# A change to a kernel

A Trainium2 kernel in raw Bass. Each change is traced through the code before it is run; then its result is given, and at the end why.

## The inputs

From the reference program:

~~~python
kernel_name = 'mk_gnn_preln_d2_gnn_r8_42a9e3'
~~~

The reference program's inputs, by name, type and shape:

~~~text
x: float32 [6250, 128]
src: int32 [106250]
dst: int32 [106250]
edge_attr_64: float32 [106250, 64]
edge_weight: float32 [106250]
L0_gnn_W: float32 [128, 128]
L0_gnn_b_lin: float32 [128]
L0_gnn_alpha: float32 [1, 4, 64]
L0_gnn_bias: float32 [128]
L1_gnn_We1: float32 [64, 128]
L1_gnn_be1: float32 [128]
L1_gnn_We2: float32 [128, 128]
L1_gnn_be2: float32 [128]
L1_gnn_Wt: float32 [1, 128]
L1_gnn_bt: float32 [128]
L1_gnn_Wn1: float32 [256, 128]
L1_gnn_bn1: float32 [128]
L1_gnn_Wn2: float32 [128, 128]
L1_gnn_bn2: float32 [128]
~~~

## The kernel

This version passes the check below. Parts that the changes do not touch are left out, as marked.

~~~python
from contextlib import ExitStack
import concourse.bass as bass
from concourse import mybir
from concourse.alu_op_type import AluOpType as ALU
P = 128
N = 6250
E = 106250
CH = 128
EC = 64
HEADS = 4
HC = CH // HEADS
SH = 2
NB = (N + P - 1) // P
NPAD = NB * P
UA = 3
UNITS_A = -(-NB // UA)
X_PARTS = [(0, 1), (1, 2), (2, 4), (4, 6), (6, 8), (8, 11), (11, 14), (14, UNITS_A)]
UB = 4
UNITS = -(-NB // UB)
TG = 4
GE = TG * P
RG = 8
HALF = RG // 2
GROUPS = -(-E // (GE * RG)) * RG
TILES = GROUPS * TG
ROUNDS = GROUPS // RG
EPAD = TILES * P
RT = RG * TG
ACCW = (N + P + P - 1) // P * P
BIG = 1.0e38
EPS = 1e-5
LCOL = 5
RW = CH + SH
FW = CH + HEADS
Q4 = P // TG
RING = 3 * RG
SPAN_SIZES = [HALF] + [RG] * (ROUNDS - 1) + [HALF]
SPANS = [(sum(SPAN_SIZES[:r]), z) for r, z in enumerate(SPAN_SIZES)]
TURNS = len(SPANS)
RAW_TURNS = 2
WCOL = 4 * SH * (RT + 2)
CARRY = WCOL + 2 * SH * (RT + 2)
# ... lines 43 to 51 stand in the diff
PROJ_SLOTS = 3
LINE_SLOTS = 3
ACT_BATCH = 16
ACT_TURNS = 4
ACT_ROUND = P // ACT_TURNS
ACT_TILES0 = [SPANS[r][0] * TG + 1 for r in range(ACT_TURNS + 2, TURNS, ACT_TURNS)]
SHORT = E // P
EMPTY = range(SHORT, TILES)
BATCH = 16
ENDS = [max(0, N - max(0, E - (g + 1) * GE)) // P if g < GROUPS - 1 else NB for g in range(GROUPS)]
FIRST_END = next(g for g in range(GROUPS) if ENDS[g] > 0)
PARTS = GROUPS - FIRST_END
CUTS = [0] + ENDS[FIRST_END:]
assert all(0 < y - x <= TG for x, y in zip(CUTS, CUTS[1:]))
LAST, CLOSE = TURNS - 1, TURNS - 2
STAGES = [0, SPANS[LAST][0] - FIRST_END, PARTS]
assert STAGES == [0, 9, 13] and SPANS[CLOSE][1] == RG
PART_SLOTS = 4
ACT_ROWS = 4
ACT_STEP = P // ACT_ROWS
ACT_TILES = [g * TG for g in range(ACT_STEP + 2, GROUPS, ACT_STEP)]
assert sum(SPAN_SIZES) == GROUPS and all(z % HALF == 0 for z in SPAN_SIZES)
def gnn_layers(nc, a, out, table1, table2, table3):
    fp32, bf16, i32 = mybir.dt.float32, mybir.dt.bfloat16, mybir.dt.int32
    ACT = mybir.ActivationFunctionType
    AX = mybir.AxisListType
    ds = bass.ds
    ctx = ExitStack()
    with ctx:
        ctx.enter_context(nc.allow_non_contiguous_dma(reason="columns of 128 numbers"))
        def sb(name, shape, dt=fp32, st=ctx):
            return st.enter_context(nc.sbuf_tensor(name, shape, dt))
        def sem(name):
            return ctx.enter_context(nc.semaphore(name))
        pair = [ctx.enter_context(nc.psum_tensor(f"pair{n}", [P, 2, 512], fp32)) for n in range(2)]
        upper = [ctx.enter_context(nc.psum_tensor(f"bank{n}", [P, 512], fp32)) for n in range(4, 8)]
        bank = [pair[n // 2][:, n % 2, :] for n in range(4)] + [b[:, :] for b in upper]
        both_sums = [pair[n][:, :, :] for n in range(2)]
        row_sums = [bank[0], bank[2]]
        stat_sums = [bank[1], bank[3]]
        x_rows = sb("x_rows", [P, NB, CH])
        feat = sb("feat", [P, NB, FW])
        logit = feat[:, :, CH:]
        acc2 = sb("acc2", [P, 2, ACCW])
        acc = acc2[:, 0, :]
        acc_w = acc2[:, 1, :]
        ident = sb("ident", [P, P])
        iota_row = sb("iota_row", [P, P])
        iota_col = sb("iota_col", [P, 1])
        iota_int = sb("iota_int", [P, P], i32)
        iota_cint = sb("iota_cint", [P, 1], i32)
        eps_col = sb("eps_col", [P, 1])
        dst_rel = sb("dst_rel", [P, TILES])
        dst_first = sb("dst_first", [1, TILES], i32)
        index = sb("index", [P, TILES], i32)
        onehot = sb("onehot", [P, 2, TG, P])
        count = sb("count", [P, NB])
        bn2_all = sb("bn2_all", [P, CH])
        wn2 = sb("wn2", [P, CH])
        x1_out = sem("x1_out")
        first_in, idx_in, dst_in, rel_done = (sem(n) for n in ("first_in", "idx_in", "dst_in", "rel_done"))
        with ExitStack() as st:
            rows0 = sb("rows0", [P, RING * TG, RW], st=st)
            spare = rows0[:, GROUPS % RING * TG:RING * TG, :].rearrange("p t c -> p (t c)")
            spare_after = GROUPS - GROUPS % RING
            sums_t, top, den = (spare[:, o * NB:(o + m) * NB].rearrange("p (b c) -> p b c", b=NB) for o, m in ((0, LCOL + SH), (8, HEADS), (12, HEADS)))
            parts = spare[:, 16 * NB:24 * NB].rearrange("p (k b c) -> p k b c", k=2, b=NB)
            part = spare[:, 24 * NB:24 * NB + PART_SLOTS * TG * CH].rearrange("p (k m c) -> p k m c", k=PART_SLOTS, c=CH)
            own_scale, sum_scale = parts[:, 1], parts[:, 0]
            rows_x = sb("rows_x", [P, LINE_SLOTS, RW], st=st)
            line_index = sb("line_index", [1, (len(LINE_TILES) + 1) * P], i32, st)
            bias_all = sb("bias_all", [P, CH], st=st)
            dst_int = sb("dst_int", [P, TILES], i32, st)
            act_index0 = dst_int[0:1, 0:len(ACT_TILES0) * P]
            first_all = sb("first_all", [P, TILES], i32, st)
            dn = sb("dn", [SH * (RT + 2) - 2, 2, P + 2], i32, st)
            line = sb("line", [SH * (RT + 2) - 2, P + 2], st=st)
            wide = [SH * (RT + 2) - 2, P]
            ends = sb("ends", wide, st=st)
            pen_f = sb("pen_f", wide, st=st)
            pen_b = sb("pen_b", wide, st=st)
            head_pen = sb("head_pen", wide, st=st)
            tail_pen = sb("tail_pen", wide, st=st)
            row_pen = sb("row_pen", [SH * (RT + 2) - 2, 2], st=st)
# ... lines 136 to 143 stand in the diff
            select = sb("select", [1, SH, P], st=st)
            select_w = sb("select_w", [1, SH, P], st=st)
            factor = sb("factor", [P, 1], st=st)
            factor_w = sb("factor_w", [P, 1], st=st)
            edge_w = sb("edge_w", [P, 2, RT, LCOL], st=st)
            sizes = sorted({z for _, z in SPANS})
            pens = {z: sb(f"pens{z}", [1, 2, SH * (z * TG + 2)], st=st) for z in sizes}
            edge_of = {z: sb(f"edge_of{z}", [1, 2, SH * (z * TG + 2)], st=st) for z in sizes}
            runs = {z: sb(f"runs{z}", [1, 2, SH * (z * TG + 2)], st=st) for z in sizes}
            lg_cols = {z: sb(f"lg_cols{z}", [P, SH * (z * TG + 2)], st=st) for z in sizes}
            normed = sb("normed", [P, 2, UA, CH], st=st)
            feats_t = sb("feats_t", [P, 2, UA * P], st=st)
            moments0 = sb("moments0", [P, WORK * UA, 6], st=st)
            mean_var0 = sb("mean_var0", [P, WORK * UA, 2], st=st)
            rows_w = moments0[:, :, :].rearrange("p m s -> p (m s)")[:, 0:2 * RW].rearrange("p (k c) -> p k c", k=2)
            std0 = sb("std0", [P, WORK * UA], st=st)
            rstd0 = sb("rstd0", [P, WORK * UA], st=st)
            shift0 = sb("shift0", [P, WORK * UA], st=st)
            w0 = sb("w0", [P, CH], st=st)
            w0_t = sb("w0_t", [P, CH], st=st)
# ... lines 164 to 170 stand in the diff
                sem(n) for n in ("w_in", "alpha_in", "blin_in", "const_set", "iota_done", "sel_done"))
            w_t, w_tc, blin_done, wa_done, wa_copied, ba_ready = (sem(n) for n in ("w_t", "w_tc", "blin_done", "wa_done", "wa_copied", "ba_ready"))
            moments_in, mean_done, std0_done, rstd_in, norm_done, normed_in, turned, copied, projected, rows_done, logits_in, table_out = (
                sem(n) for n in ("moments_in", "mean_done", "std0_done", "rstd_in", "norm_done", "normed_in", "turned", "copied", "projected", "rows_done",
                                 "logits_in", "table_out"))
            zero_done, w2_in, raw_idx_in, own_t, own_in = (sem(n) for n in ("zero_done", "w2_in", "raw_idx_in", "own_t", "own_in"))
            def starts(w):
                return min(w * UA, NB) if w < UNITS_A else (w - UNITS_A) * UA
            def size(w):
                return (NB - (UNITS_A - 1) * UA) if w == UNITS_A - 1 else UA
            def ahead(w):
                return sum(size(v) for v in range(w))
            def taken(w):
                s = slice(starts(w), starts(w) + size(w))
                return x_rows[:, s, :] if w < UNITS_A else rows0[:, s, 0:CH]
            def given(w):
                s = slice(starts(w), starts(w) + size(w))
                return feat[:, s, :] if w < UNITS_A else rows0[:, s, :]
            def width(w):
                return FW if w < UNITS_A else RW
            def kept(w):
                return slice(w * UA, w * UA + size(w))
            def product(w):
                return bank[4 + w % 3][:, 0:size(w) * width(w)].rearrange("p (m n) -> p m n", n=width(w))
            def converted(r):
                last = (SPANS[r][0] + SPANS[r][1]) * TG
                return UNITS_A + -(-last // UA)
            bias_in, biased, dn_used, set_done, sc = (
                sem(n) for n in ("bias_in", "biased", "dn_used", "set_done", "sc"))
            dn_in = [sem(f"dn_in{q}") for q in range(2)]
            (pen_ready, pen_turned, lg_kept, lg_turned, seg_ready, ends_turned, rows_ready, carry_turned, delta_ready, spread, shift_ready,
             top_ready, w_ready, w_turned, ew_ready, factor_done) = (
                sem(n) for n in ("pen_ready", "pen_turned", "lg_kept", "lg_turned", "seg_ready", "ends_turned", "rows_ready", "carry_turned",
                                 "delta_ready", "spread", "shift_ready", "top_ready", "w_ready", "w_turned", "ew_ready", "factor_done"))
            oh0, scaled0, agg0, acc0 = (sem(n) for n in ("oh0", "scaled0", "agg0", "acc0"))
            half_in = [sem(f"half_in{s}") for s in range(RING // HALF)]
            line_in = [sem(f"line_in{s}") for s in range(LINE_SLOTS)]
            line_index_in = sem("line_index_in")
            act_row_in = [sem(f"act_row_in{s}") for s in range(2)]
            act_index0_in = sem("act_index0_in")
            sw_t, b_chain, e_in, e_done, s_t, cb_ready, ca_ready, owned, own, sums_kept, parted, mixed, count_kept, tail_in = (
                sem(n) for n in ("sw_t", "b_chain", "e_in", "e_done", "s_t", "cb_ready", "ca_ready", "owned", "own", "sums_kept", "parted", "mixed",
                                 "count_kept", "tail_in"))
            def blocks_of(u):
                return slice(CUTS[u], CUTS[u + 1])
            def spread_of(u):
                return CUTS[u + 1] - CUTS[u]
            def heads(v):
                return v.rearrange("p b (h c) -> p b h c", c=HC)
            def per_head(v, u, n):
                return v[:, blocks_of(u), 0:n].unsqueeze(3).broadcast_to([P, spread_of(u), n, HC])
            def block_rows(b, u):
                return b[:, 0:spread_of(u) * P].rearrange("p (m c) -> p m c", c=CH)
            def stage(i):
                return slice(CUTS[STAGES[i]], CUTS[STAGES[i + 1]])
            def stage_of(u):
                return next(i for i in range(2) if u < STAGES[i + 1])
            turns_taken = ["t0", "t1", "t2", "t3", "t4", "t5", "t6", "t7", "t8", "s0", "s1", "s2", "s3", "t9", "t10", "t11", "t12",
                           "s4", "s5", "s6", "s7", "s8", "s9", "s10", "s11", "s12"]
            def stat_bank(u):
                return bank[6 + turns_taken.index(f"t{u}") % 2]
            def sum_bank(u):
                return bank[6 + turns_taken.index(f"s{u}") % 2]
            def tiles(r):
                return SPANS[r][1] * TG
            def pitch(r):
                return tiles(r) + 2
            def lines(r):
                return SH * pitch(r) - 2
            def groups(r):
                return range(SPANS[r][0], SPANS[r][0] + SPANS[r][1])
            def gathered_until(g):
                own = [n for n in range((g // HALF + 1) * HALF * TG) if n // TG % RING // HALF == g % RING // HALF and n not in LINE_TILES and n not in ACT_TILES0 and n not in EMPTY]
                return 16 * len(own)
            def line_total(j):
                return 16 * P * (j // LINE_SLOTS + 1)
            def row_of(n):
                if n in LINE_TILES:
                    return rows_x[:, LINE_TILES.index(n) % LINE_SLOTS, :]
                if n in ACT_TILES0:
                    return rows_w[:, ACT_TILES0.index(n) % 2, :]
                return rows0[:, n % (RING * TG), :]
            def ring_parts(r):
                n, end = SPANS[r][0] * TG, (SPANS[r][0] + SPANS[r][1]) * TG
                cuts = sorted({n, end, *(x for x in range(n, end) if x % (RING * TG) == 0), *(x + d for x in LINE_TILES + ACT_TILES0 for d in (0, 1) if n <= x + d < end)})
# ... lines 256 to 262 left out
            def first_sync(sp):
# ... lines 264 to 267 left out
                def halo(r):
                    at = sum(SH * pitch(q) for q in range(r))
                    sp.dma_start(dn[0:lines(r), r % 2, :], a["dst_halo"][at:at + lines(r), :]).then_inc(dn_in[r % 2], 16)
                regs = [sp.alloc_register(f"line{q}") for q in range(BATCH)]
                def line(j):
                    if j >= LINE_SLOTS:
                        sp.wait_ge(agg0, LINE_TILES[j - LINE_SLOTS] // TG + 1)
# ... lines 275 to 300 left out
                for j in range(len(LINE_TILES)):
                    line(j)
                sp.wait_ge(agg0, SHORT // TG - RING + 1)
                for o in range(0, E % P, BATCH):
                    fill = min(BATCH, E % P - o)
                    sp.load(regs[0:fill], line_index[0:1, len(LINE_TILES) * P + o:len(LINE_TILES) * P + o + fill])
# ... lines 307 to 313 left out
            def first_gpsimd(gp):
# ... lines 315 to 323 left out
                for n in range(RAW):
                    gp.indirect_dma_start(rows0[:, n, 0:CH], None, a["x"],
                                          bass.IndirectOffsetOnAxis(index[:, n:n + 1], 0)).then_inc(half_in[n // (TG * HALF)], 16)
                gp.wait_ge(idx_in, 16)
                gp.wait_ge(table_out, 16 * UNITS_A)
                for g in range(RAW // TG, GROUPS):
                    if g >= RING:
                        gp.wait_ge(agg0, g - RING + 1)
                    for n in range(g * TG, (g + 1) * TG):
                        if n not in LINE_TILES and n not in ACT_TILES0 and n not in EMPTY:
                            gp.indirect_dma_start(rows0[:, n % (RING * TG), :], None, table1,
                                                  bass.IndirectOffsetOnAxis(index[:, n:n + 1], 0)).then_inc(half_in[g % RING // HALF], 16)
# ... lines 336 to 339 left out
                def own_term(u):
                    gp.wait_ge(owned, u + 1)
                    gp.wait_ge(mixed, u + 1)
                    gp.tensor_tensor(x_rows[:, blocks_of(u), 0:SH * HC], x_rows[:, blocks_of(u), 0:SH * HC], feat[:, blocks_of(u), 0:SH * HC],
                                     ALU.add).then_inc(own, 1)
# ... lines 345 to 352 left out
            def first_vector(dve):
                regs = [dve.alloc_register(f"first0_{q}") for q in range(HALF * TG)]
# ... lines 355 to 370 left out
                def statistics(w):
# ... lines 372 to 374 left out
                    if w >= UNITS_A:
                        for s in range(starts(w) // (TG * HALF), (starts(w) + size(w) - 1) // (TG * HALF) + 1):
                            dve.wait_ge(half_in[s], 16 * TG * HALF)
# ... lines 378 to 388 left out
                def evacuate(w):
# ... lines 390 to 393 left out
                    dve.tensor_tensor(given(w), product(w), bias_ext[:, 0:width(w)].unsqueeze(1).broadcast_to([P, size(w), width(w)]),
                                      ALU.add).then_inc(rows_done, 1)
# ... lines 396 to 436 left out
                def scan_rows(r):
# ... lines 438 to 440 left out
                    note(dve.tensor_tensor_scan(fore[0:n, :], pen_f[0:n, :], bank[4][0:n, 0:P], -BIG, ALU.add, ALU.max))
                    settle()
                    dve.tensor_tensor_scan(seg_max[0:n, ::-1], pen_b[0:n, ::-1], fore[0:n, ::-1], -BIG, ALU.add, ALU.max).then_inc(seg_ready, 1)
                def scan_row_ends(r):
# ... lines 445 to 448 left out
                    dve.tensor_tensor_scan(runs[z][:, 0, :], pens[z][:, 0, :], edge_of[z][:, 0, :], -BIG, ALU.add, ALU.max).then_inc(rows_ready, 1)
                    dve.tensor_tensor_scan(runs[z][:, 1, ::-1], pens[z][:, 1, ::-1], edge_of[z][:, 1, ::-1], -BIG, ALU.add, ALU.max).then_inc(rows_ready, 1)
# ... lines 451 to 456 left out
                def full_maxima(r):
                    n = lines(r)
                    dve.wait_ge(carry_turned, r + 1)
                    note(dve.scalar_tensor_tensor(with_prev[0:n, :], head_pen[0:n, :], bank[5][0:n, CARRY:CARRY + 1], seg_max[0:n, :], ALU.add, ALU.max))
                    settle()
                    note(dve.scalar_tensor_tensor(top0[0:n, :], tail_pen[0:n, :], bank[5][0:n, CARRY + 1:CARRY + 2], with_prev[0:n, :], ALU.add, ALU.max))
                    settle()
                    dve.tensor_tensor(shifted[0:n, :], bank[4][0:n, 0:P], top0[0:n, :], ALU.subtract).then_inc(shift_ready, 1)
                    dve.tensor_tensor(weights[0:n, 1, :], top0[0:n, :], ends[0:n, :], ALU.mult).then_inc(top_ready, 1)
                def first_of(g):
                    dve.load(regs, dst_first[0:1, g * TG:(g + HALF) * TG])
                    return [dve.snap(v, min_val=0, max_val=N) for v in regs]
                def rescale(r, at):
                    dve.wait_ge(factor_done, 2 * (r + 1))
                    note(dve.tensor_scalar(acc[:, ds(at[0], 1)], acc[:, ds(at[0], 1)], factor[:, 0:1], None, ALU.mult))
                    note(dve.tensor_scalar(acc_w[:, ds(at[0], 1)], acc_w[:, ds(at[0], 1)], factor_w[:, 0:1], None, ALU.mult))
# ... lines 473 to 475 left out
                def add(n, v):
                    if n:
                        dve.wait_ge(acc0, n)
                    dve.tensor_tensor(acc2[:, :, ds(v, P)], acc2[:, :, ds(v, P)], both_sums[n // TG % 2][:, :, n % TG * P:(n % TG + 1) * P],
                                      ALU.add).then_inc(acc0, 1)
                def sum_group(g, at):
                    dve.wait_ge(agg0, g + 1)
                    for t in range(TG):
                        if g + 2 < GROUPS:
                            mask((g + 2) * TG + t)
                        add(g * TG + t, at[t])
# ... lines 487 to 505 left out
                at = first_of(0)
                dve.wait_ge(zero_done, 2 * ZERO_PARTS + 1)
                dve.wait_ge(own_in, UNITS_A)
                rescale(0, at)
# ... lines 510 to 514 left out
                def gather_stats(u):
                    dve.wait_ge(sw_t, u + 1)
                    dve.tensor_reduce(sums_t[:, blocks_of(u), 0:LCOL], block_rows(stat_bank(u), u).rearrange("p b (t c) -> p b c t", t=TG)[:, :, 0:LCOL, :],
                                      AX.X, ALU.add).then_inc(sums_kept, 1)
                def maxima_of(i):
                    s = stage(i)
                    dve.wait_ge(sums_kept, STAGES[i + 1])
                    link(dve.tensor_tensor(top[:, s, :], sums_t[:, s, SH + 1:], logit[:, s, :], ALU.max))
                    dve.tensor_tensor(parts[:, 0, s, :], sums_t[:, s, SH + 1:], top[:, s, :], ALU.subtract).then_inc(e_in, 1)
                    dve.tensor_tensor(parts[:, 1, s, :], logit[:, s, :], top[:, s, :], ALU.subtract).then_inc(e_in, 1)
                    dve.tensor_copy(count[:, s], sums_t[:, s, SH:SH + 1].rearrange("p b o -> p (b o)")).then_inc(count_kept, 1)
                def shares(i):
                    s = stage(i)
                    m = s.stop - s.start
                    dve.wait_ge(e_done, i + 1)
                    dve.tensor_tensor(den[:, s, 0:SH], sums_t[:, s, 0:SH], sum_scale[:, s, 0:SH], ALU.mult).then_inc(b_chain, 1)
                    link(dve.tensor_tensor(den[:, s, SH:], sums_t[:, s, SH:SH + 1].broadcast_to([P, m, SH]), sum_scale[:, s, SH:], ALU.mult))
                    linked[0] += 1
                    dve.wait_ge(b_chain, linked[0])
                    link(dve.tensor_tensor(den[:, s, :], den[:, s, :], own_scale[:, s, :], ALU.add))
                    link(dve.reciprocal(den[:, s, :], den[:, s, :]))
                    dve.tensor_tensor(own_scale[:, s, :], own_scale[:, s, :], den[:, s, :], ALU.mult).then_inc(cb_ready, 1)
                    dve.tensor_tensor(sum_scale[:, s, :], sum_scale[:, s, :], den[:, s, :], ALU.mult).then_inc(ca_ready, 1)
                def scaled_sums(u):
                    dve.wait_ge(ca_ready, stage_of(u) + 1)
                    dve.wait_ge(s_t, u + 1)
                    if u >= PART_SLOTS:
                        dve.wait_ge(mixed, u - PART_SLOTS + 1)
                    dve.tensor_tensor(heads(part[:, u % PART_SLOTS, 0:spread_of(u)]), heads(block_rows(sum_bank(u), u)), per_head(sum_scale, u, HEADS),
                                      ALU.mult).then_inc(parted, 1)
                def mix(u):
                    dve.wait_ge(parted, u + 1)
                    dve.tensor_tensor(x_rows[:, blocks_of(u), :], x_rows[:, blocks_of(u), :], part[:, u % PART_SLOTS, 0:spread_of(u)], ALU.add).then_inc(mixed, 1)
                for r in range(1, LAST):
                    span = groups(r - 1)
                    for k, g in enumerate(span):
                        if k and k % HALF == 0:
                            at = first_of(g)
                        sum_group(g, at[k % HALF * TG:(k % HALF + 1) * TG])
                        if g < NB:
                            dve.tensor_tensor(x_rows[:, g, :], x_rows[:, g, :], bias_all[:, :], ALU.add).then_inc(biased, 1)
                        if k == 0:
                            penalties(r)
                        if k == 2:
                            keep_row_penalties(r)
                    at = first_of(groups(r)[0])
                    scan_rows(r)
                    scan_row_ends(r)
                    full_maxima(r)
                    dve.wait_ge(acc0, (span[-1] + 1) * TG)
                    rescale(r, at)
                dve.wait_ge(biased, NB)
                dve.wait_ge(agg0, spare_after)
                link(dve.tensor_copy(sums_t[:, :, LCOL:], logit[:, :, SH:]))
                logits_at, ends_at, carries_at, _ = parts_after(LAST)
                for k, g in enumerate(groups(CLOSE)):
                    if k == HALF:
                        at = first_of(g)
                    sum_group(g, at[k % HALF * TG:(k % HALF + 1) * TG])
                    if k == 0:
                        penalties(LAST)
                    if k == 2:
                        keep_row_penalties(LAST)
                    if k == logits_at:
                        scan_rows(LAST)
                    if k == ends_at:
                        scan_row_ends(LAST)
                    if k == carries_at:
                        full_maxima(LAST)
                    if k >= 1:
                        gather_stats(k - 1)
                g1 = SPANS[LAST][0]
                at = first_of(g1)
                gather_stats(7)
                gather_stats(8)
                maxima_of(0)
                dve.wait_ge(acc0, g1 * TG)
                rescale(LAST, at)
                shares(0)
                sum_group(g1, at[0:TG])
                scaled_sums(0)
# ... lines 596 to 611 stand in the diff
                mix(4)
                scaled_sums(6)
                mix(5)
                scaled_sums(7)
                mix(6)
                scaled_sums(8)
                mix(7)
                scaled_sums(9)
                mix(8)
                scaled_sums(10)
                mix(9)
                scaled_sums(11)
                mix(10)
                scaled_sums(12)
                mix(11)
                mix(12)
                dve.wait_ge(count_kept, 2)
            def first_tensor(pe):
                pe.wait_ge(w_in, 16)
                pe.wait_ge(sel_done, 3)
                pe.transpose(bank[7][:, 0:P], w0[:, :], ident[:, :]).then_inc(w_t, 1)
                pe.wait_ge(w_tc, 1)
                pe.wait_ge(alpha_in, 16 * HEADS)
                pe.matmul(bank[7][:, P:P + HEADS], w0_t[:, :], alpha_bd[:, :], start=True, stop=True)
                pe.wait_ge(blin_done, 1)
                pe.matmul(bank[7][:, P + 8:P + 8 + HEADS], blin_rep[:, :], alpha_bd[:, :], start=True, stop=True).then_inc(wa_done, 1)
                def turn(w):
                    pe.wait_ge(normed_in, ahead(w + 1))
                    if w >= 2:
                        pe.wait_ge(copied, w - 1)
                    for j in range(size(w)):
                        last = pe.transpose(row_sums[w % 2][:, j * P:(j + 1) * P], normed[:, w % 2, j, :], ident[:, :])
                    last.then_inc(turned, 1)
                def project(w):
                    if w == 0:
                        pe.wait_ge(wa_copied, 2)
                    pe.wait_ge(copied, w + 1)
                    if w >= 3:
                        pe.wait_ge(rows_done, w - 2)
                    for j in range(size(w)):
                        last = pe.matmul(product(w)[:, j, :], feats_t[:, w % 2, j * P:(j + 1) * P], w0_ext[:, 0:width(w)], start=True, stop=True)
                    last.then_inc(projected, 1)
                for s in range(WORK + 1):
                    if s < WORK:
                        turn(s)
                    if s >= 1:
                        project(s - 1)
                def turn_own(w):
                    if w == 0:
                        pe.wait_ge(logits_in, UNITS_A)
                        pe.wait_ge(copied, WORK)
                    if w >= 2:
                        pe.wait_ge(own_in, w - 1)
                    for j in range(size(w)):
                        last = pe.transpose(row_sums[w % 2][:, j * P:(j + 1) * P], feat[:, starts(w) + j, 0:CH], ident[:, :])
                    last.then_inc(own_t, 1)
                for w in range(UNITS_A):
                    turn_own(w)
                pe.wait_ge(set_done, 5 + 2 * SH + 3 * len(sizes))
                def turn_penalties(r):
                    n, step = lines(r), SH * pitch(r)
                    pe.wait_ge(pen_ready, r + 1)
                    for way in range(2):
                        last = pe.transpose(bank[5][0:1, way * step:way * step + n], row_pen[0:n, way:way + 1], ident[0:n, 0:n])
                    last.then_inc(pen_turned, 1)
                def turn_logits(r):
                    n = lines(r)
                    pe.wait_ge(lg_kept, sum(len(ring_parts(q)) for q in range(r + 1)))
                    pe.transpose(bank[4][0:n, 0:P], lg_cols[SPANS[r][1]][:, 0:n], ident[:, :]).then_inc(lg_turned, 1)
                def turn_row_ends(r):
                    n, step = lines(r), SH * pitch(r)
                    pe.wait_ge(seg_ready, r + 1)
                    for way, col in enumerate((P - 1, 0)):
                        last = pe.transpose(bank[5][0:1, (2 + way) * step:(2 + way) * step + n], seg_max[0:n, col:col + 1], ident[0:n, 0:n])
                    last.then_inc(ends_turned, 1)
                def turn_carries(r):
                    n = lines(r)
                    pe.wait_ge(rows_ready, 2 * (r + 1))
                    for way in range(2):
                        last = pe.matmul(bank[5][0:n, CARRY + way:CARRY + way + 1], runs[SPANS[r][1]][:, way, 2 * way:2 * way + n], ident[0:1, 0:1], start=True, stop=True)
# ... lines 692 to 706 left out
                def sum_group(r, g):
                    k = g - SPANS[r][0]
                    if k == 0:
                        pe.wait_ge(ew_ready, 2 * (r + 1))
                    pe.wait_ge(oh0, (g + 1) * TG)
                    if g >= 2:
                        pe.wait_ge(acc0, (g - 1) * TG)
                    for t in range(TG):
                        pe.matmul(stat_sums[g % 2][t * Q4:t * Q4 + LCOL, t * P:(t + 1) * P], edge_w[:, r % 2, k * TG + t, :], onehot[:, g % 2, t, :],
                                  start=True, stop=True)
                    if k == 0:
                        spread_delta(r)
                    pe.wait_ge(scaled0, (g + 1) * TG * SH)
                    for t in range(TG):
                        last = pe.matmul(row_sums[g % 2][:, t * P:(t + 1) * P], row_of(g * TG + t)[:, 0:CH], onehot[:, g % 2, t, :], start=True, stop=True)
                    last.then_inc(agg0, 1)
# ... lines 723 to 746 left out
                for r in range(1, LAST):
                    for k, g in enumerate(groups(r - 1)):
                        sum_group(r - 1, g)
# ... lines 750 to 756 left out
                for k, g in enumerate(groups(CLOSE)):
                    sum_group(CLOSE, g)
# ... lines 759 to 772 left out
                g1 = SPANS[LAST][0]
                sum_group(LAST, g1)
                turn_sums(0)
                turn_sums(1)
                sum_group(LAST, g1 + 1)
                turn_sums(2)
                sum_group(LAST, g1 + 2)
                turn_sums(3)
                turn_stats(9)
                sum_group(LAST, g1 + 3)
# ... lines 783 to 786 left out
            def first_scalar(act):
# ... lines 788 to 800 left out
                def normalize(w):
# ... lines 802 to 804 left out
                    for j in range(size(w)):
                        at = w * UA + j
                        act.activation(normed[:, w % 2, j, :], taken(w)[:, j, :], ACT.Relu, scale=rstd0[:, at:at + 1],
                                       bias=shift0[:, at:at + 1]).then_inc(normed_in, 1)
# ... lines 809 to 820 left out
                act.activation(blin_rep[:, :], ident[:, :], ACT.Identity, bias=blin_col[:, 0:1], scale=0.0).then_inc(blin_done, 1)
# ... lines 822 to 838 left out
                def keep_logits(r):
# ... lines 840 to 843 left out
                    for g in groups(r)[::HALF]:
                        act.wait_ge(half_in[g % RING // HALF], gathered_until(g))
                    for n, end in ring_parts(r):
                        o = n - SPANS[r][0] * TG
                        into = lg_cols[SPANS[r][1]][:, :].rearrange("p (h n) -> p h n", h=SH)[:, :, o:o + end - n]
                        if n in LINE_TILES:
                            j = LINE_TILES.index(n)
# ... lines 851 to 862 left out
                def halo(r):
                    at = sum(SH * pitch(q) for q in range(r))
                    act.wait_ge(dn_used, r - 1)
                    act.dma_start(dn[0:lines(r), r % 2, :], a["dst_halo"][at:at + lines(r), :]).then_inc(dn_in[r % 2], 16)
# ... lines 867 to 886 left out
                def fetch(r):
# ... lines 888 to 893 left out
                    if k == 0 and j >= 2:
                        act.wait_ge(agg0, ACT_TILES0[j - 2] // TG + 1)
# ... lines 896 to 901 left out
                for r in range(TURNS):
# ... lines 903 to 905 left out
                    for k, g in enumerate(groups(r)):
# ... lines 907 to 913 left out
                        if k == HALF - 1 and r + 3 < TURNS:
# ... lines 915 to 921 left out
        with ExitStack() as st:
# ... lines 923 to 933 left out
            line_index1 = sb("line_index1", [1, (len(LINE_TILES1) + 1) * P], i32, st)
# ... lines 935 to 943 left out
            ea = sb("ea", [EC, 2, HALF * GE], st=st)
            ts = sb("ts", [P, 2, HALF * GE], st=st)
# ... lines 946 to 984 left out
            def line_of(g):
                return LINE_TILES1.index(g * TG) if g * TG in LINE_TILES1 else None
            def act_line_of(g):
                return ACT_TILES.index(g * TG) if g * TG in ACT_TILES else None
            def fetched(g):
                return 16 * sum(n not in LINE_TILES1 and n not in ACT_TILES and n not in EMPTY
# ... lines 991 to 993 left out
            def edges(g):
                return slice(g % HALF * GE, (g % HALF + 1) * GE)
            def second_sync(sp):
# ... lines 997 to 1006 left out
                def load(q):
                    e0 = q * HALF * GE
                    if q >= 2:
                        sp.wait_ge(h1, HALF * (q - 1))
                        sp.wait_ge(gt, HALF * (q - 1))
                    sp.dma_start(ea[:, q % 2, :], a["ea_t"][:, e0:e0 + HALF * GE]).then_inc(ea_in[q % 2], 16)
                    sp.dma_start(ts[:, q % 2, :], a["ts"][e0:e0 + HALF * GE].partition_broadcast(P)).then_inc(ts_in[q % 2], 16)
# ... lines 1014 to 1019 left out
                def tail():
                    sp.wait_ge(radd, SHORT // TG - RG1 + 1)
                    for o in range(0, E % P, BATCH):
                        fill = min(BATCH, E % P - o)
                        sp.load(regs[0:fill], line_index1[0:1, len(LINE_TILES1) * P + o:len(LINE_TILES1) * P + o + fill])
# ... lines 1025 to 1038 left out
                for j, n in enumerate(LINE_TILES1):
                    if j >= LINE_SLOTS:
                        sp.wait_ge(radd, LINE_TILES1[j - LINE_SLOTS] // TG + 1)
                    for b, o in enumerate(range(0, P, BATCH)):
                        if loaded * HALF < GROUPS and (loaded - 1) * HALF <= (j * LINE_STEP + b * LINE_STEP * BATCH // P):
# ... lines 1044 to 1046 left out
                for q in range(loaded, GROUPS // HALF):
                    if q == GROUPS // HALF - 1:
# ... lines 1049 to 1058 left out
            def second_gpsimd(gp):
                def gather(g, table):
                    for t in range(TG):
                        n = g * TG + t
                        if n not in LINE_TILES1 and n not in ACT_TILES and n not in EMPTY:
# ... lines 1064 to 1070 left out
                for g in range(RAW1, GROUPS):
# ... lines 1072 to 1074 left out
            def skewed(parts, after=None):
                for s in range(GROUPS + 3):
                    for lag, part_of in parts:
                        if 0 <= s - lag < GROUPS:
# ... lines 1079 to 1081 left out
            def second_tensor(pe):
# ... lines 1083 to 1103 left out
                def first_product(g):
                    if g % HALF == 0:
                        pe.wait_ge(ea_in[g // HALF % 2], 16 * (g // RG + 1))
                    if g >= 2:
                        pe.wait_ge(r1, g - 1)
                    pe.matmul(bank[g % 2][:, :], we1[:, :], ea[:, g // HALF % 2, edges(g)], start=True, stop=True).then_inc(h1, 1)
# ... lines 1110 to 1142 left out
                last_product(GROUPS + 3)
            def second_scalar(act):
# ... lines 1145 to 1152 left out
                def normalize(u):
# ... lines 1154 to 1156 left out
                    for j in range(members(u)):
                        at = u * UB + j
                        act.activation(normed_of(u)[:, j, :], taken1(u)[:, j, :], ACT.Relu, scale=rstd1[:, at:at + 1],
                                       bias=shift1[:, at:at + 1]).then_inc(hrelu1, 1)
# ... lines 1161 to 1184 left out
                def time_gate(g):
                    if g % HALF == 0:
                        act.wait_ge(ts_in[g // HALF % 2], 16 * (g // RG + 1))
                    if g >= 2:
                        act.wait_ge(efd, g - 1)
                    act.activation(gate[:, g % 2], ts[:, g // HALF % 2, edges(g)], ACT.Sigmoid, bias=bt[:, 0:1], scale=wt[:, 0:1]).then_inc(gt, 1)
# ... lines 1191 to 1210 left out
            def second_vector(dve):
# ... lines 1212 to 1227 left out
                def evacuate(u):
# ... lines 1229 to 1231 left out
                    dve.tensor_tensor(given1(u), psum_rows(bank[4 + u % 2], u), bn1_all[:, :].unsqueeze(1).broadcast_to([P, members(u), CH]),
                                      ALU.add).then_inc(rows1, 1)
# ... lines 1234 to 1243 left out
                regs = [dve.alloc_register(f"first1_{q}") for q in range(HALF * TG)]
# ... lines 1245 to 1251 left out
                def gated(g):
# ... lines 1253 to 1256 left out
                    dve.scalar_tensor_tensor(ef[:, g % 2], bank[2 + g % 2][:, :], be2[:, 0:1], gate[:, g % 2], ALU.add, ALU.mult).then_inc(efd, 1)
                def add_sender(g):
# ... lines 1259 to 1268 left out
                    if i is not None:
                        dve.wait_ge(act_in[i % 2], 16 * P * (i // 2 + 1))
                        dve.tensor_tensor(pre[:, g % 2, 0:1], z[:, 0:1], rows_z[:, i % 2:i % 2 + 1, :], ALU.add).then_inc(line_added, 1)
                        dve.wait_ge(line_added, sum(LINE_TILES1[q] < g * TG for q in range(len(LINE_TILES1))) + i + 1)
                        dve.tensor_tensor(pre[:, g % 2, 1:TG], z[:, 1:TG], rows[:, g % RG1, 1:TG], ALU.add).then_inc(radd, 1)
                    elif j is None:
                        dve.tensor_tensor(pre[:, g % 2], z, rows[:, g % RG1], ALU.add).then_inc(radd, 1)
                    else:
                        dve.wait_ge(line1_in[j % LINE_SLOTS], 16 * P * (j // LINE_SLOTS + 1))
                        dve.tensor_tensor(pre[:, g % 2, 0:1], z[:, 0:1], rows_y[:, j % LINE_SLOTS:j % LINE_SLOTS + 1, :], ALU.add).then_inc(line_added, 1)
                        dve.wait_ge(line_added, j + sum(n < g * TG for n in ACT_TILES) + 1)
                        dve.tensor_tensor(pre[:, g % 2, 1:TG], z[:, 1:TG], rows[:, g % RG1, 1:TG], ALU.add).then_inc(radd, 1)
                at = [None]
                def add(g):
                    if g % HALF == 0:
                        dve.load(regs, dst_first[0:1, g * TG:(g + HALF) * TG])
                        at[0] = [dve.snap(r, min_val=0, max_val=N) for r in regs]
                    dve.wait_ge(agg1, g + 1)
                    for t in range(TG):
                        v = at[0][g % HALF * TG + t]
                        if g or t:
                            dve.wait_ge(acc1, g * TG + t)
                        dve.tensor_tensor(acc[:, ds(v, P)], acc[:, ds(v, P)], bank[6 + g % 2][:, t * P:(t + 1) * P], ALU.add).then_inc(acc1, 1)
                def base(s):
                    b, k = divmod(s, HALF)
                    if b < NB and k == 0:
                        dve.tensor_tensor(x_rows[:, b, :], x_rows[:, b, :], feat[:, b, 0:CH], ALU.add).then_inc(base1, 1)
                    if b < NB and k == 2:
                        dve.wait_ge(base1, 2 * b + 1)
                        dve.scalar_tensor_tensor(x_rows[:, b, :], bn2_all[:, :], count[:, b:b + 1], x_rows[:, b, :], ALU.mult, ALU.add).then_inc(base1, 1)
                def output(s):
# ... lines 1300 to 1308 left out
                    dve.tensor_tensor(x_rows[:, closed(i), :], bank[6 + g % 2][:, 0:m * P].rearrange("p (m c) -> p m c", m=m), x_rows[:, closed(i), :],
                                      ALU.add).then_inc(o_done, 1)
                skewed(((2, masks), (1, gated), (2, add_sender), (3, add)), output)
                output(GROUPS + 3)
# ... lines 1313 to 1333 left out
def kernel(**inputs):
# ... lines 1335 to 1349 left out
    feed = {
# ... lines 1351 to 1353 left out
        "src_lines": np.ascontiguousarray(src.reshape(TILES, P)[LINE_TILES + [SHORT]]).reshape(1, -1),
        "src_lines1": np.ascontiguousarray(src.reshape(TILES, P)[LINE_TILES1 + [SHORT]]).reshape(1, -1),
# ... lines 1356 to 1378 left out
~~~

## The check

Each version is built for the chip and then run in the instruction-level simulator with its race detector on. The run must end, and the outputs must be finite and agree with the reference within bounds. A version can fail by a data race, a semaphore race, a deadlock, NaN or inf, wrong values, a read of memory that it has not written, or a refusal by the build. The simulator fills memory that was never written with NaN and refuses most reads of bytes that still belong to an earlier tile.

## Change 1, to the kernel above

~~~diff
--- before.py
+++ after.py
@@ -43,9 +43,9 @@
 RAW = sum(SPAN_SIZES[:RAW_TURNS]) * TG
 WORK = UNITS_A + RAW // UA
 ZERO_PARTS = 5
-LINE_TILES = [g * TG for g in range(28, GROUPS, 14)]
-LINE_STEP = 15
-LINE_TILES1 = [g * TG for g in range(LINE_STEP + 7, GROUPS, LINE_STEP)]
+LINE_TILES = [g * TG for g in [*range(20, GROUPS - RG - HALF, 13), GROUPS - HALF]]
+LINE_STEP = 14
+LINE_TILES1 = [g * TG for g in range(LINE_STEP + 8, GROUPS, LINE_STEP)]
 RAW1 = 8
 RG1 = 12
 WORK1 = UNITS + RAW1
@@ -136,8 +136,9 @@
             same = sb("same", [1, 1], st=st)
             fore = sb("fore", wide, st=st)
             seg_max = sb("seg_max", wide, st=st)
-            with_prev = sb("with_prev", wide, st=st)
-            top0 = sb("top0", wide, st=st)
+            with_prev = fore
+            blin_rep = sb("blin_rep", [P, P], st=st)
+            top0 = blin_rep
             shifted = sb("shifted", wide, st=st)
             weights = sb("weights", [SH * (RT + 2) - 2, 2, P], st=st)
             delta = sb("delta", [1, 2, SH], st=st)
@@ -164,7 +165,6 @@
             w0_ext = sb("w0_ext", [P, FW], st=st)
             alpha_bd = sb("alpha_bd", [P, HEADS], st=st)
             blin_col = sb("blin_col", [P, 1], st=st)
-            blin_rep = sb("blin_rep", [P, P], st=st)
             bias_ext = sb("bias_ext", [P, FW], st=st)
             x_in = [sem(f"x_in{c}") for c in range(len(X_PARTS))]
             w_in, alpha_in, blin_in, const_set, iota_done, sel_done = (
@@ -596,16 +596,28 @@
                 sum_group(g1 + 1, at[TG:2 * TG])
                 scaled_sums(1)
                 mix(0)
-                sum_group(g1 + 2, at[2 * TG:3 * TG])
+                n = (g1 + 2) * TG
+                dve.wait_ge(agg0, g1 + 3)
+                add(n, at[2 * TG])
                 scaled_sums(2)
+                add(n + 1, at[2 * TG + 1])
                 mix(1)
-                sum_group(g1 + 3, at[3 * TG:4 * TG])
+                add(n + 2, at[2 * TG + 2])
                 scaled_sums(3)
-                for u in range(9, 13):
-                    gather_stats(u)
+                add(n + 3, at[2 * TG + 3])
+                mix(2)
+                n = (g1 + 3) * TG
+                dve.wait_ge(agg0, g1 + 4)
+                add(n, at[3 * TG])
+                gather_stats(9)
+                add(n + 1, at[3 * TG + 1])
+                mix(3)
+                add(n + 2, at[3 * TG + 2])
+                gather_stats(10)
+                add(n + 3, at[3 * TG + 3])
+                gather_stats(11)
+                gather_stats(12)
                 maxima_of(1)
-                mix(2)
-                mix(3)
                 scaled_sums(4)
                 shares(1)
                 scaled_sums(5)
~~~

### Trace

1. Hunks in diff order.
   - Constants: `LINE_TILES`, `LINE_STEP`, `LINE_TILES1` change, and with them `rows_x`, `line_index`, `line_in`, `line_index1`, `rows_y`, `line1_in`, `line_added`.
   - `with_prev` becomes `fore`, and `top0` becomes `blin_rep`, which is allocated earlier.
   - The old `blin_rep` allocation is removed.
   - The tail of `first_vector`: `sum_group(g1 + 2)` and `sum_group(g1 + 3)` are opened into waits and `add` calls, interleaved with `scaled_sums`, `mix` and `gather_stats` (banks 0..3, banks 6/7, `acc0`, `parted`, `mixed`, `sums_kept`).

2. Base numbers. `GE` = 512 and `GE*RG` = 4096; 106250/4096 rounds up to 26, so `GROUPS` = 208 and `TILES` = 832. `SHORT` = 830 and `EMPTY` = 830, 831. `SPANS[LAST][0]` = 204, so `g1` = 204. With 204 − `FIRST_END` = 9, `FIRST_END` = 195 and `PARTS` = 13, which agrees with the assert.

3. New `LINE_TILES` groups: `range(20, 196, 13)` gives 20, 33, 46, 59, 72, 85, 98, 111, 124, 137, 150, 163, 176, 189, then 204. That is 15 entries against 13 before. Raw tiles end at 48 (group 11) and the first line tile is 80, so they do not meet. `ACT_TILES0` entries are 1 modulo 4, while line tiles are 0 modulo 4, so the lists are disjoint. Slot reuse: `line(3)` waits for `agg0 >= 21`, and `line(14)` for `agg0 >= 164`. Tile 816 belongs to turn 26, whose logits are needed while groups 196..203 are summed, well after 164. The tail waits for `agg0 >= 184`, also reachable. `line_total(14)` = 16·128·5, and slot 2 receives j = 2, 5, 8, 11, 14, five fills. `gathered_until` and the gather loop exclude the same tiles. This list is consistent.

4. Space in the first block. `line_index` grows from 14·128·4 = 7168 to 16·128·4 = 8192 bytes. `with_prev` and `top0` each release 512 bytes. The net is 0. The second block's `line_index1` grows by 512 bytes; the total there cannot be formed from the printed lines.

5. Is `fore` still read when `with_prev` overwrites it? Its reader is the scan into `seg_max`, which increments `seg_ready`. `turn_row_ends` waits for that, then come `ends_turned`, `rows_ready` and `carry_turned`, and `full_maxima` waits for `carry_turned >= r + 1`. The read has completed. `with_prev` itself is read by the `top0` instruction, followed by `note(...)`/`settle()`; the next `fore` write comes after that. Closed.

6. Is `blin_rep` still read when `top0` is first written? Its reader is the second setup matmul, which increments `wa_done`. The first `top0` write follows `carry_turned`, incremented by a much later matmul on the same engine. The Trainium skill's TensorE page states that matmuls start and complete in program order. `blin_rep` has 128 rows and `top0` uses at most `SH*(RT+2)-2` = 66. Both new names are bound before use. Closed.

7. Opened groups. For g = 206, `g + 2 < GROUPS` is false, and likewise for 207, so no `mask` is lost. n = 824, and `add(824)` waits for `acc0 >= 824`; the next group starts at 828. `agg0 >= 207` and `>= 208` match `sum_group(g)`'s `g + 1`. Indices `at[8..11]` and `at[12..15]` match the former slices.

8. Could the interleaving make a cycle with TensorE? TensorE does `turn_sums(2)`, group 206, `turn_sums(3)`, `turn_stats(9)`, group 207. Group 206 needs `acc0 >= 820`, met after group 204; group 207 needs 824, met after group 205. `scaled_sums(2)` and `(3)` precede the wait for 208, so banks 6/7 can be released for `t9` and `t10`. `gather_stats(9)` asks for a turn issued before group 207. `gather_stats(10)` comes after three adds of group 207; the waits inside `turn_stats` are left out, so its exact `acc0` value is not visible. `mix(2)` and `mix(3)` follow their `parted` producers. No cycle appears in printed lines.

9. New `LINE_TILES1` groups: `range(22, 208, 14)` gives 22, 36, 50, 64, 78, 92, 106, 120, 134, 148, 162, 176, 190, 204. `ACT_STEP` = 128//4 = 32, so `ACT_TILES` groups are 34, 66, 98, 130, 162, 194. Group 162 is in both. The earlier list, step 15 (22, 37, ..., 157, 172, 187, 202), shared none. Does the double membership matter?

10. `add_sender(162)`: `line_of` gives 10 and `act_line_of` gives 4. `if i is not None:` comes first, so the `rows_z` branch runs. Before it, `line_added` holds 10 line increments (j = 0..9) and 4 act increments, 14. Its own makes 15. The wait is `sum(LINE_TILES1[q] < 648)` + 4 + 1 = 10 + 5 = 15. This passes with proper data, and the line branch for j = 10 never runs.

11. `add_sender(176)`: j = 11, i is None, so the last branch runs. The add increments `line_added` from 15 to 16. Then `dve.wait_ge(line_added, j + sum(n < g * TG for n in ACT_TILES) + 1)` asks for 11 + 5 + 1 = 17. Every printed increment of `line_added` sits in this function, on this queue, behind the wait. Could another be in the omitted lines before the branch? The preceding groups' counts balance exactly without one: g = 22 asks 1, g = 34 asks 1 + 0 + 1 = 2, g = 36 asks 1 + 1 + 1 = 3. VectorE therefore waits for ever at group 176.

12. Side effect: nobody waits on `line1_in[1]` for j = 10. Line 13 refills slot 1 after `radd >= 163`, without a wait on `line1_in[1]` for line 10's writes. Are they reached before the stall? Line 12 is interleaved with loads paced by `h1` and `gt`. A load near j = 12, b = 7 (q = 46 if pacing is tight) needs `h1 >= 180` and `gt >= 180`, at the edge of what the stalled pipeline supplies. The exact load count is in omitted lines, so whether line 13 is reached first is uncertain.

13. Weighing. The first layer's aliases and reordered tail hold in the printed lines. The collision at group 162 leaves `line_added` one short, and the wait at group 176 is unsatisfiable on every schedule. The forecast is a hang in the second layer's VectorE stream.

Verdict before the run: it deadlocks (chance of passing: 3 in 100).

### Result

The version deadlocked.

~~~text
DeadlockException: Deadlock detected!
simulate(): machine quiescent with 6 timeline(s) still parked — deadlock:
  Core 0: DVE waits for an instruction of its own.
  Core 0: DVE is stuck at I-73647 (TensorTensor, kernel.py:1292): line_added (Sem245) is 16 and must be >= 17. DVE I-74323 (TensorTensor, kernel.py:1290) would add 1, but comes 258 instructions after this wait, on the same engine; 2 more instructions would add to it.
  Core 0: PL is stuck at I-5130 (RegisterMove, just before kernel.py:1076): radd (Sem233) is 176 and must be >= 177. DVE I-73647 (TensorTensor, kernel.py:1292) would add 1, but DVE is stuck at it; 31 more instructions would add to it.
  Core 0: SP is stuck at I-46417 (DMACopy, kernel.py:1024): gt (Sem230) is 179 and must be >= 180. ACT I-20197 (Activation, kernel.py:1202) would add 1, but comes 13 instructions after I-20162, where ACT is stuck; 28 more instructions would add to it.
  Core 0: ACT is stuck at I-20162 (EventSemaphore, just before kernel.py:1207): radd (Sem233) is 176 and must be >= 177. DVE I-73647 (TensorTensor, kernel.py:1292) would add 1, but DVE is stuck at it; 31 more instructions would add to it.
  Core 0: PE is stuck at I-54452 (EventSemaphore, just before kernel.py:1144): r2 (Sem234) is 176 and must be >= 177. ACT I-20163 (Activation, kernel.py:1207) would add 1, but comes 1 instruction after I-20162, where ACT is stuck; 31 more instructions would add to it.
~~~

## Trying a fix

Step 9 finds the group, 162, that is in both lists, and steps 10 and 11 the count: VectorE's `line_added` is 16 and must be >= 17 at group 176. The other engines' waits, such as `radd` at 176 for 177, follow from that stall.

~~~diff
--- before.py
+++ after.py
@@ -46,5 +46,5 @@
 LINE_TILES = [g * TG for g in [*range(20, GROUPS - RG - HALF, 13), GROUPS - HALF]]
 LINE_STEP = 14
-LINE_TILES1 = [g * TG for g in range(LINE_STEP + 8, GROUPS, LINE_STEP)]
+LINE_TILES1 = [g * TG for g in range(LINE_STEP + 7, GROUPS, LINE_STEP)]
 RAW1 = 8
 RG1 = 12
~~~

The line groups become 21, 35, ..., 161, 175, 189, 203, apart from 34, 66, 98, 130, 162 and 194. `line_added` is asked for 15 at 161, 16 at 162 and 17 at 175, each supplied. Fourteen lines remain, so buffers keep their sizes. Each line is needed one group sooner; the loads interleaved with line j ask for at most about 14j + 12, well before group 14j + 21. Left-out lines and the unrun closing groups are the remaining risk. Chance of passing: 88 in 100.

The patched version passed the check.

The run confirms that the patched lists let the second layer end with right values and no race report; the patched version was not run on a chip. The patch cures the fault. It keeps the step of 14 and all fourteen lines, giving up only the start at group 22. No assert keeps `LINE_TILES1` and `ACT_TILES` apart, so a later change of step could bring the fault back.

## Why change 1 failed

The deciding rule comes from the code: the wait on `line_added` sums over both lists, while a group in either list takes one branch and increments once, so a group in both leaves the count one short at the wait of every later listed group. Before the change the step of 15 gave lists that share no group. A chip would hang too: the Trainium skill's page on debugging hangs names unsatisfiable semaphore waits as a usual cause.

The trace in hindsight. The forecast before the first run was right, and steps 9 to 11 decided it. Step 11 was cautious about omitted lines; the message confirms that nothing else adds in time. Step 12's doubt is partly settled: the load q = 46 falls at j = 12, b = 7, and SP was likely stopped at that load, before line 13 and its refill of slot 1. That refill was therefore likely not reached. In the patched version every line has its own branch and wait. Step 8 rested partly on the omitted waits of `turn_stats`; the patched version keeps that tail and passed.

To carry over. When the start or step of a tile list changes and another list selects tiles of the same sequence, intersect the two lists by hand, and recount any semaphore target that sums over both against a branch that increments once per group.
